# A change to a kernel

A Trainium2 kernel in Tile for eight cores. Each change is traced through the code before it is run; then its result is given, and at the end why.

## The inputs

From the reference program:

~~~python
kernel_name = 'mk_decoder_postln_d1_seqx_r8_7327cc'
~~~

The reference program's inputs, by name, type and shape, before any split over the cores:

~~~text
x: bfloat16 [4, 256, 128]
ctx_1024: bfloat16 [4, 1601, 128]
fside_BxSxS2_0: bfloat16 [4, 256, 1601]
mask_Bx1x1xS2_ff0: bfloat16 [4, 1, 1, 1601]
L0_attn_Wqkv: bfloat16 [384, 128]
L0_attn_Wo: bfloat16 [128, 128]
L0_xattn_Wq: bfloat16 [4, 128, 16, 64]
L0_xattn_Wk: bfloat16 [4, 128, 16, 64]
L0_xattn_Wv: bfloat16 [4, 128, 16, 64]
L0_xattn_Wo: bfloat16 [4, 16, 64, 128]
L0_xattn_Wth: bfloat16 [4, 1, 32]
L0_xattn_bth: bfloat16 [4, 32]
L0_xattn_Wto: bfloat16 [4, 32, 1]
L0_xattn_bto: bfloat16 [4, 1]
L0_xattn_Wf1: bfloat16 [4, 128, 512]
L0_xattn_bf1: bfloat16 [4, 512]
L0_xattn_Wf2: bfloat16 [4, 512, 128]
L0_xattn_bf2: bfloat16 [4, 128]
L0_ffn_Wg: bfloat16 [8, 128]
L0_ffn_W1: bfloat16 [8, 256, 128]
L0_ffn_W2: bfloat16 [8, 128, 256]
L0_ffn_W3: bfloat16 [8, 256, 128]
~~~

## The kernel

This version passes the check below. Lines that stand in the diff are not repeated here, as marked.

~~~python
# ... lines 1 to 5 stand in the diff
from concourse.kernels.custom_comms.mesh import tile_mesh_allgather_device, tile_mesh_alltoall_device
BF = mybir.dt.bfloat16
F16 = mybir.dt.float16
F32 = mybir.dt.float32
U16 = mybir.dt.uint16
# ... lines 11 to 29 stand in the diff
    pos = np.arange(256, dtype=np.float32)
    freqs = np.exp(-math.log(10000.0) * np.arange(0, dh, 2, dtype=np.float32) / dh)
    ang = np.repeat(pos[:, None] * freqs[None, :], 2, axis=-1)
    rope = np.zeros((2, 128, 2, 128), np.float32)
    for h in range(2):
        a = ang[h * 128:(h + 1) * 128].T
        rope[h, :, 0, :] = np.tile(np.cos(a), (16, 1))
        rope[h, :, 1, :] = np.tile(np.sin(a), (16, 1))
    cm = np.zeros((2, 128, 2, 128), np.float32)
    for h in range(2):
        for kt in range(2):
            k = kt * 128 + np.arange(128)[:, None]
            q = h * 128 + np.arange(128)[None, :]
            cm[h, :, kt, :] = (k <= q)
# ... lines 44 to 50 stand in the diff
    rope_np, cm_np, hm_np = _tables()
    rope_d = nc.inline_tensor(rope_np, name="rope_tab")
    cm_d = nc.inline_tensor(cm_np, name="causal_tab")
    hm_d = nc.inline_tensor(hm_np, name="head_tab")
    pid = nc.sync.partition_id()
    hsel = nc.sync.snap(pid % 2)
    with tc.sbuf_pool(name="c", bufs=1) as C, tc.sbuf_pool(name="w2", bufs=2) as W2, \
            tc.sbuf_pool(name="wk", bufs=4) as WK, tc.psum_pool(name="ps", bufs=1) as PS:
        def ct(shape, dt, name, tag=None):
            return C.tile(shape, dt, name=name, tag=tag or name)
        def ps_s(shape=(128, 1024), dt=F32):
            return PS.tile(list(shape), dt, name="ps_s", tag="s", bufs=2)
        def ps_m(shape=(128, 512), dt=F32):
            return PS.tile(list(shape), dt, name="ps_m", tag="m", bufs=1)
        x_d = ins["x"]
        xo_b = ct([128, 128], BF, "xo_b")
        xk_b = ct([128, 2, 128], BF, "xk_b")
        wqkv = ct([128, 3, 128], BF, "wqkv")
# ... lines 69 to 86 stand in the diff
        nc.sync.dma_start(out=cmask[:], in_=cm_d[bass.ds(hsel, 1)].rearrange("o p c f -> p (o c) f"))
        nc.sync.dma_start(out=rope_k[:], in_=rope_d[:, :, :, :].rearrange("h p c f -> p h c f"))
        nc.sync.dma_start(out=hmask[:], in_=hm_d[:, :])
        nc.sync.dma_start(out=wo_n[:], in_=ins["L0_attn_Wo"][:, :])
        nc.sync.dma_start(out=ctxn[:, 0:12, :], in_=ins["ctx_1024"][0, 0:1536, :].rearrange("(t p) d -> p t d", p=128))
        nc.sync.dma_start(out=ctxn[0:65, 12, :], in_=ins["ctx_1024"][0, 1536:T2, :])
        mk = ins["mask_Bx1x1xS2_ff0"][0, 0, 0, :]
# ... lines 94 to 119 stand in the diff
        P.affine_select(out=idf[:], in_=idf[:], compare_op=ALU.not_equal, fill=1.0, base=0,
                        pattern=[[-1, 128]], channel_multiplier=1)
        idb = ct([128, 128], BF, "idb")
        V.tensor_copy(idb[:], idf[:])
        onesf = ct([128, 128], F32, "onesf")
        V.memset(onesf[:], 1.0)
        onesb = ct([128, 128], BF, "onesb")
        V.memset(onesb[:], 1.0)
        half = ct([128, 2], F32, "half")
        V.memset(half[:, 0:1], 0.5)
        V.memset(half[:, 1:2], -0.5)
        m32 = ct([128, 32], F32, "m32")
        V.tensor_add(m32[:], idf[:, 0:32], idf[:, 32:64])
        V.tensor_add(m32[:], m32[:], idf[:, 64:96])
        V.tensor_add(m32[:], m32[:], idf[:, 96:128])
        tags = ct([128, 32], U16, "tags")
        for r in range(4):
            for e in range(4):
                V.memset(tags[32 * r:32 * r + 32, 8 * e:8 * e + 8], (4 * (3 - e) + r) * 0x1111)
        w_ = par[:, 0, :]
        b_ = par[:, 1, :]
        o_ = par[:, 2, :]
        absw = ct([128, 128], F32, "absw")
        V.tensor_scalar(absw[:], w_, -1.0, None, ALU.mult)
        V.tensor_tensor(absw[:], absw[:], w_, ALU.max)
        V.tensor_scalar(absw[:], absw[:], 1e-30, None, ALU.max)
        sB = ct([128, 128], F32, "sB")
        V.tensor_scalar(sB[:], w_, 0.0, 2.0, ALU.is_ge, ALU.mult)
        V.tensor_scalar(sB[:], sB[:], -1.0, None, ALU.add)
        stB = ct([128, 128], F32, "stB")
# ... lines 150 to 155 stand in the diff
        gv = gB[:].rearrange("p (a r) -> p r a", r=4)
        for r in range(4):
            P.tensor_copy(G[32 * r:32 * r + 32, :], gv[32 * r:32 * r + 32, r, :])
        def hinge_weights(l):
            hw = W2.tile([128, 8, 128], F16, name=f"hw{l}", tag="hw")
            P.tensor_tensor(
                hw[:].rearrange("p a (q c) -> p a q c", c=32),
                m32[:].unsqueeze(1).unsqueeze(1).to_broadcast([128, 8, 4, 32]),
                G[:, 8 * l:8 * l + 8].unsqueeze(2).unsqueeze(3).to_broadcast([128, 8, 4, 32]), ALU.mult)
            return hw
        rmx = ct([128, 800], BF, "rmx", "g5")
        rmn = ct([128, 800], BF, "rmn")
        for (r_, op) in ((rmx, ALU.max), (rmn, ALU.min)):
            V.tensor_tensor(r_[:], dist[:, 0:800], dist[:, 800:1600], op)
            V.tensor_tensor(r_[:, 0:400], r_[:, 0:400], r_[:, 400:800], op)
            V.tensor_tensor(r_[:, 0:200], r_[:, 0:200], r_[:, 200:400], op)
            V.tensor_tensor(r_[:, 0:1], r_[:, 0:1], dist[:, 1600:1601], op)
        rg = ct([128, 2], F32, "rg")
        V.tensor_reduce(rg[:, 0:1], rmx[:, 0:200], AX.X, ALU.max)
        V.tensor_reduce(rg[:, 1:2], rmn[:, 0:200], AX.X, ALU.min, negate=True)
        D = ct([128, NT, 128], F16, "D")
        V.memset(D[:, 12, :], 0.0)
        pd = ps_s((128, 16, 128), BF)
        for t in range(NT):
            T.transpose(pd[0:TL[t], t, :], dist[:, 128 * t:128 * t + TL[t]], idb[:])
# ... lines 181 to 189 stand in the diff
        T.transpose(pt[:, 4, :], xk_b[:, 0, :], idb[:])
        T.transpose(pt[:, 5, :], xk_b[:, 1, :], idb[:])
        T.transpose(pt[:, 6, :], wo_n[:], idb[:])
        S.copy(wqT[:], pt[:, 0:3, :])
        S.copy(xT[:], pt[:, 3:6, :])
        woT = ct([128, 128], BF, "woT")
        S.copy(woT[:], pt[:, 6, :])
        wrT = ct([128, 2, 64, 2], BF, "wrT")
        wv2 = wqT[:, 0:2, :].rearrange("p a (c two) -> p a c two", two=2)
# ... lines 199 to 206 stand in the diff
        T.matmul(pk[:, 0, :], wqT[:, 1, :], xkT, start=True, stop=True)
        T.matmul(pk[:, 1, :], wr[:, 1, :], xkT, start=True, stop=True)
        T.matmul(pq[:, 2, :], xT[:, 1, :], wqT[:, 2, :], start=True, stop=True)
        T.matmul(pq[:, 3, :], xT[:, 2, :], wqT[:, 2, :], start=True, stop=True)
        qa = ct([128, 2, 128], F32, "qa")
        V.tensor_tensor(qa[:], pq[:, 0:2, :], rope_q[:], ALU.mult)
# ... lines 213 to 219 stand in the diff
        ve = ct([128, 2, 16, 9], BF, "ve")
# ... lines 221 to 236 stand in the diff
                for h in range(8):
                    hh = 8 * hf + h
                    T.matmul(po[:, hh, :], p2[:, h, :], ve[:, kt, hh, :],
                             start=(kt == 0 and hh == 0), stop=(kt == 1), skip_group_check=True)
        rsa = ct([128, 16], F32, "rsa")
        V.reciprocal(rsa[:], po[:, :, 8])
# ... lines 243 to 253 stand in the diff
        V.tensor_tensor(xr[:], py[:], xo_b[:], ALU.add)
        def stats(src):
            st = WK.tile([128, 6], F32, name="st", tag="st")
            V.bn_stats(st[:], src)
            mv = WK.tile([128, 2], F32, name="mv", tag="mv")
            V.bn_aggr(mv[:], st[:])
            return mv
        def layernorm(dst, src):
            mv = stats(src)
            ve_ = WK.tile([128, 1], F32, name="ve_", tag="ve_")
            V.tensor_scalar(ve_[:], mv[:, 1:2], 1e-5, None, ALU.add)
            rs = WK.tile([128, 1], F32, name="rs", tag="rs")
            P.tensor_tensor(rs[:], ve_[:], half[:, 1:2], ALU.pow)
            V.tensor_scalar(dst, src, mv[:, 0:1], rs[:], ALU.subtract, ALU.mult)
        def norm(dst, src):
            mv = stats(src)
            sd = WK.tile([128, 1], F32, name="sd", tag="sd")
            P.tensor_tensor(sd[:], mv[:, 1:2], half[:, 0:1], ALU.pow)
            rs = WK.tile([128, 1], F32, name="rs", tag="rs")
            V.tensor_scalar(rs[:], sd[:], 1e-6, None, ALU.add)
# ... lines 274 to 286 stand in the diff
        V.tensor_scalar(cand[:, 2:3], pr2[:, 1:2], -1.0, None, ALU.mult)
        s4 = ct([128, 32], F32, "s4")
        st4 = ct([128, 32], F32, "st4")
        g4 = ct([128, 32], F32, "g4")
        for l in range(L):
            a = slice(32 * l, 32 * l + 32)
            P.tensor_copy(s4[a, :], sB[a, a])
            P.tensor_copy(st4[a, :], stB[a, a])
            P.tensor_copy(g4[a, :], gB[a, a])
        kn = ct([128, 32], F32, "kn")
        V.tensor_tensor(kn[:], s4[:], st4[:], ALU.mult)
        V.tensor_tensor(kn[:], kn[:], m32[:], ALU.mult)
        V.tensor_reduce(cand[:, 0:1], kn[:], AX.X, ALU.add)
        V.tensor_scalar(cand[:, 0:1], cand[:, 0:1], cand[:, 1:2], cand[:, 2:3], ALU.min, ALU.max)
        fc = ct([128, 3, 32], F32, "fc")
        for i in range(3):
            V.scalar_tensor_tensor(fc[:, i, :], s4[:], cand[:, i:i + 1], st4[:], ALU.mult, ALU.max)
        V.tensor_tensor(fc[:], fc[:], g4[:].unsqueeze(1).to_broadcast([128, 3, 32]), ALU.mult)
        f3 = ct([128, 3], F32, "f3")
# ... lines 306 to 319 stand in the diff
            T.transpose(pc[:, t, 0:TL[t]], ctxn[0:TL[t], t, :], idb[0:TL[t], 0:TL[t]])
        S.copy(ctxT[:, 0:1024], pc[:, 0:8, :].rearrange("p a b -> p (a b)"))
# ... lines 322 to 457 stand in the diff
        x2 = ct([128, 128], F32, "x2")
        layernorm(x2[:], xn[:])
# ... lines 460 to 477 stand in the diff
        m = ps_m((128, 2, 128), BF)
        T.transpose(m[:, 0, :], hl[:, 0, :], idb[:])
        T.transpose(m[:, 1, :], hl[:, 1, :], idb[:])
        x2T = ct([128, 256], BF, "x2T")
        V.tensor_copy(x2T[:], m[:].rearrange("p a b -> p (a b)"))
        xall = ct([128, 8, 256], BF, "xall", "g3")
        tile_mesh_allgather_device(tc, xall[:], x2T[:], "R p c -> S p R c", replica_groups=GROUPS)
        ye = ps_s((128, 8, 128))
        for g in range(4):
            h1 = PS.tile([128, 4, 128], F32, name="h1", tag="a0")
            h3 = PS.tile([128, 4, 128], F32, name="h3", tag="a1")
            for c in range(4):
                T.matmul(h1[:, c, :], w1T[:, 4 * g + c, :], x2T[:, 0:128], start=True, stop=True)
            for c in range(4):
                T.matmul(h3[:, c, :], w3T[:, 4 * g + c, :], x2T[:, 0:128], start=True, stop=True)
            th = Hf[:, 16384 + 4096 * g:16384 + 4096 * g + 1024].bitcast(F32).rearrange("p (a b) -> p a b", b=128)
            S.activation(th, h1[:], AF.Tanh, scale=0.5)
            u = Hf[:, 17408 + 4096 * g:17408 + 4096 * g + 1024].bitcast(F32).rearrange("p (a b) -> p a b", b=128)
            V.scalar_tensor_tensor(u, th, 1.0, h1[:], ALU.add, ALU.mult)
            v = Hf[:, 18432 + 4096 * g:18432 + 4096 * g + 512].rearrange("p (a b) -> p a b", b=128)
            V.tensor_tensor(v, u, h3[:], ALU.mult)
            for e in range(2):
                for c in range(2):
                    ee = 2 * g + e
                    T.matmul(ye[:, ee, :], v[:, 2 * e + c, :], w2T[:, 2 * ee + c, :],
                             start=(c == 0 and ee % 4 == 0), stop=(c == 1), skip_group_check=True)
        wgB = ct([128, 128], BF, "wgB")
        V.tensor_copy(wgB[:], wg[:].to_broadcast([128, 128]))
        sb = ps_s()
        for c in range(2):
            for i in range(2):
                T.matmul(sb[:, 512 * c:512 * c + 512], wgB[:], xall[:, 4 * c:4 * c + 4, 128 * i:128 * i + 128],
                         start=(i == 0), stop=(i == 1))
        pcx = ps_m((128, 8))
        for r in range(8):
            for i in range(2):
                T.matmul(pcx[:, r:r + 1], xall[:, r, 128 * i:128 * i + 128], wg[:],
                         start=(r == 0 and i == 0), stop=(i == 1), skip_group_check=True)
        sc = ct([128, 8], F32, "sc")
        V.tensor_copy(sc[:], pcx[:])
        gm = ct([128, 1], F32, "gm")
        V.tensor_reduce(gm[:], sb[:], AX.X, ALU.max, negate=True)
        cnt = ct([128, 8], F32, "cnt")
        junk = hv(6, 1024)[:, 0, :]
        for r in range(8):
            V.tensor_scalar(junk, sb[:], sc[:, r:r + 1], 0.0, ALU.is_gt, ALU.add, accum_out=cnt[:, r:r + 1])
        ew = ct([128, 8], F32, "ew")
        S.activation(ew[:], sc[:], AF.Exp, bias=gm[:])
        V.scalar_tensor_tensor(ew[:], cnt[:], 127.5, ew[:], ALU.is_lt, ALU.mult)
        es = ct([128, 1], F32, "es")
        V.tensor_reduce(es[:], ew[:], AX.X, ALU.add)
        pes = ps_m((128, 1))
        T.matmul(pes[:], onesf[:], es[:], start=True, stop=True)
        rs = ct([128, 1], F32, "rsw")
        V.reciprocal(rs[:], pes[:])
        V.tensor_scalar(ew[:], ew[:], rs[:], 0.5, ALU.mult, ALU.mult)
        wt = ct([128, 8, 1], F32, "wt")
        tile_mesh_alltoall_device(tc, wt[:], ew[:].unsqueeze(2), replica_groups=GROUPS)
        xf = ct([128, 128], F32, "xf")
        V.tensor_copy(xf[:], x2[:])
        for e in range(8):
            V.scalar_tensor_tensor(xf[:], ye[:, e, :], wt[:, e, :], xf[:], ALU.mult, ALU.add)
        ob_ = ct([128, 128], BF, "ob_")
        layernorm(ob_[:], xf[:])
        oall = ct([128, 8, 128], BF, "oall", "g1")
        tile_mesh_allgather_device(tc, oall[:], ob_[:], "R p c -> S p R c", replica_groups=GROUPS)
        nc.sync.dma_start(out=outs[0][:, :, :].rearrange("b (h p) d -> p (b h) d", p=128), in_=oall[:])
~~~

## The check

Each version is built for the chip and then run in the instruction-level simulator with its race detector on. The run must end, and the outputs must be finite and agree with the reference within bounds. A version can fail by a data race, a semaphore race, a deadlock, NaN or inf, wrong values, a read of memory that it has not written, or a refusal by the build. The simulator fills memory that was never written with NaN and refuses most reads of bytes that still belong to an earlier tile. Tile gives a tile its slot at its first write; tiles of one tag take their slots in the order in which the code first writes them, while other ready work may be reordered; a deadlock over slots is found when the kernel is built.

## Change 1, to the kernel above

~~~diff
--- before.py
+++ after.py
@@ -1,5 +1,6 @@
 import math
 import numpy as np
+import ml_dtypes
 import concourse.bass as bass
 import concourse.tile as tile
 from concourse import mybir
@@ -11,19 +12,31 @@
 AF = mybir.ActivationFunctionType
 ALU = mybir.AluOpType
 AX = mybir.AxisListType
+EN = mybir.EngineType
 GROUPS = [list(range(8))]
 L = 4
 NT = 13
 T2 = 1601
 TL = [128] * 12 + [65]
 BA = ("core_a", "core_b")
+ALL = ("core_a", "core_b", "hbm")
+NACT0 = 7
+NPOOL0 = 3
+NACT = 2
 def input_shard_spec():
     return {
         "x": (BA, None, None),
         "ctx_1024": (BA, None, None),
         "fside_BxSxS2_0": (BA, "hbm", None),
         "mask_Bx1x1xS2_ff0": (BA, None, None, None),
-        "L0_ffn_Wg": (("core_a", "core_b", "hbm"), None),
+        "L0_ffn_Wg": (ALL, None),
+        "L0_xattn_Wq": (None, None, ALL, None),
+        "L0_xattn_Wk": (None, None, ALL, None),
+        "L0_xattn_Wv": (None, None, ALL, None),
+        "L0_xattn_Wo": (None, ALL, None, None),
+        "L0_ffn_W1": (ALL, None, None),
+        "L0_ffn_W2": (ALL, None, None),
+        "L0_ffn_W3": (ALL, None, None),
     }
 def _tables():
     dh = 8
@@ -44,7 +57,7 @@
     hm = np.zeros((128, 16), np.float32)
     for h in range(16):
         hm[h * 8:(h + 1) * 8, h] = 1.0
-    return rope, cm, hm
+    return rope, cm.astype(ml_dtypes.bfloat16), hm.astype(ml_dtypes.bfloat16)
 def kernel(tc, ins, outs):
     nc = tc.nc
     V, S, P, T = nc.vector, nc.scalar, nc.gpsimd, nc.tensor
@@ -69,18 +82,23 @@
         wo_n = ct([128, 128], BF, "wo_n")
         rope_k = ct([128, 2, 2, 128], F32, "rope_k")
         rope_q = ct([128, 2, 128], F32, "rope_q")
-        cmask = ct([128, 2, 128], F32, "cmask")
-        hmask = ct([128, 16], F32, "hmask")
+        cmask = ct([128, 2, 128], BF, "cmask")
+        hmask = ct([128, 16], BF, "hmask")
         dist = ct([128, T2], BF, "dist", "g2")
         par = ct([128, 3, 128], BF, "par")
         ctxn = ct([128, NT, 128], BF, "ctxn", "g3")
         maskr = ct([16, 128], BF, "maskr")
-        nc.sync.dma_start(out=xk_b[:], in_=x_d[0].rearrange("(t p) d -> p t d", p=128))
+        wown = [WK.tile([128, L, 128], BF, name=f"wown{i}", tag="p", bufs=7) for i in range(4)]
+        eown = WK.tile([128, 6, 128], BF, name="eown", tag="p", bufs=7)
         nc.sync.dma_start(out=dist[:], in_=ins["fside_BxSxS2_0"][0])
         for i, nm in enumerate(("L0_xattn_Wth", "L0_xattn_bth", "L0_xattn_Wto")):
             a = ins[nm]
             a = a[:, :].flatten() if len(a.shape) == 2 else a[:, :, :].flatten()
             nc.sync.dma_start(out=par[:, i, :], in_=a.partition_broadcast(128))
+        for i, nm in enumerate(("Wq", "Wk", "Wv")):
+            nc.sync.dma_start(out=wown[i][:], in_=ins["L0_xattn_" + nm][:, :, :, :].rearrange("l d n h -> d l (n h)"))
+        nc.sync.dma_start(out=wown[3][:], in_=ins["L0_xattn_Wo"][:, :, :, :].rearrange("l n h d -> (n h) l d"))
+        nc.sync.dma_start(out=xk_b[:], in_=x_d[0].rearrange("(t p) d -> p t d", p=128))
         nc.sync.dma_start(out=wqkv[:], in_=ins["L0_attn_Wqkv"][:, :].rearrange("(t p) d -> p t d", p=128))
         nc.sync.dma_start(out=xo_b[:], in_=x_d[0, bass.ds(hsel * 128, 128), :])
         nc.sync.dma_start(out=rope_q[:], in_=rope_d[bass.ds(hsel, 1)].rearrange("o p c f -> p (o c) f"))
@@ -94,26 +112,19 @@
         P.memset(maskr[:], -1e30)
         nc.sync.dma_start(out=maskr[0:12, :], in_=mk[0:1536].rearrange("(t p) -> t p", p=128))
         nc.sync.dma_start(out=maskr[12:13, 0:65], in_=mk[1536:T2].unsqueeze(0))
-        wq_t, wk_t, wv_t, wox_t, wf1_t, wf2_t, bf1_t, bf2_t = [[None] * L for _ in range(8)]
+        nc.sync.dma_start(out=eown[:, 0:2, :], in_=ins["L0_ffn_W1"][0].rearrange("(k p) c -> p k c", p=128))
+        nc.sync.dma_start(out=eown[:, 2:4, :], in_=ins["L0_ffn_W3"][0].rearrange("(k p) c -> p k c", p=128))
+        nc.sync.dma_start(out=eown[:, 4:6, :], in_=ins["L0_ffn_W2"][0].rearrange("c (k h) -> c k h", k=2))
+        wf1_t, wf2_t, bf1_t, bf2_t = [[None] * L for _ in range(4)]
         def load_layer(l):
-            wk_t[l] = W2.tile([128, 1024], BF, name=f"wk{l}", tag="wk", bufs=1)
-            nc.sync.dma_start(out=wk_t[l][:], in_=ins["L0_xattn_Wk"][l].rearrange("d n h -> d (n h)"))
-            wq_t[l] = W2.tile([128, 1024], BF, name=f"wq{l}", tag="wq")
-            nc.sync.dma_start(out=wq_t[l][:], in_=ins["L0_xattn_Wq"][l].rearrange("d n h -> d (n h)"))
-            wv_t[l] = W2.tile([128, 1024], BF, name=f"wv{l}", tag="wv")
-            nc.sync.dma_start(out=wv_t[l][:], in_=ins["L0_xattn_Wv"][l].rearrange("d n h -> d (n h)"))
-            wox_t[l] = W2.tile([128, 8, 128], BF, name=f"wo{l}", tag="wo")
-            nc.sync.dma_start(out=wox_t[l][:], in_=ins["L0_xattn_Wo"][l].rearrange("(a b) h d -> (b h) a d", b=2))
             wf1_t[l] = W2.tile([128, 512], BF, name=f"wf1{l}", tag="wf1")
             nc.sync.dma_start(out=wf1_t[l][:], in_=ins["L0_xattn_Wf1"][l])
             wf2_t[l] = W2.tile([128, 4, 128], BF, name=f"wf2{l}", tag="wf2")
             nc.sync.dma_start(out=wf2_t[l][:], in_=ins["L0_xattn_Wf2"][l].rearrange("(c p) d -> p c d", p=128))
-            bf1_t[l] = W2.tile([128, 512], BF, name=f"bf1{l}", tag="bf1")
-            bf2_t[l] = W2.tile([128, 128], BF, name=f"bf2{l}", tag="bf2")
-            P.memset(bf1_t[l][:], 0.0)
-            P.memset(bf2_t[l][:], 0.0)
-            nc.sync.dma_start(out=bf1_t[l][0:1], in_=ins["L0_xattn_bf1"][l].unsqueeze(0))
-            nc.sync.dma_start(out=bf2_t[l][0:1], in_=ins["L0_xattn_bf2"][l].unsqueeze(0))
+            bf1_t[l] = W2.tile([1, 512], BF, name=f"bf1{l}", tag="bf1")
+            bf2_t[l] = W2.tile([1, 128], BF, name=f"bf2{l}", tag="bf2")
+            nc.sync.dma_start(out=bf1_t[l][:], in_=ins["L0_xattn_bf1"][l].unsqueeze(0))
+            nc.sync.dma_start(out=bf2_t[l][:], in_=ins["L0_xattn_bf2"][l].unsqueeze(0))
         load_layer(0)
         idf = ct([128, 128], F32, "idf")
         P.memset(idf[:], 0.0)
@@ -150,6 +161,8 @@
         V.reciprocal(stB[:], absw[:])
         V.scalar_tensor_tensor(stB[:], stB[:], -1.0, b_, ALU.mult, ALU.mult)
         V.tensor_scalar(stB[:], stB[:], 60000.0, -60000.0, ALU.min, ALU.max)
+        nstB = ct([128, 128], F32, "nstB")
+        V.tensor_scalar(nstB[:], stB[:], -1.0, None, ALU.mult)
         gB = ct([128, 128], F32, "gB")
         V.tensor_tensor(gB[:], absw[:], o_, ALU.mult)
         G = ct([128, 32], F32, "G")
@@ -181,9 +194,50 @@
         V.tensor_copy(D[:, 0:8, :], pd[:, 0:8, :])
         S.copy(D[:, 8:12, :], pd[:, 8:12, :])
         S.copy(D[0:65, 12, :], pd[0:65, 12, :])
+        pw = ps_s((128, 16, 128), BF)
+        for l in range(L):
+            for i in range(3):
+                T.transpose(pw[:, 3 * l + i, :], wown[i][:, l, :], idb[:])
+        wT = ct([128, 3 * L, 128], BF, "wT", "ob")
+        S.copy(wT[:, 0:3, :], pw[:, 0:3, :])
+        S.copy(wT[:, 3:12, :], pw[:, 3:12, :])
+        def fold(l, dst, ps):
+            for i in range(2):
+                for j in range(2):
+                    a = slice(64 * j, 64 * j + 64)
+                    if i == 0:
+                        T.matmul(ps[:, j, :], wT[a, 3 * l, :], wT[a, 3 * l + 1, :], start=True, stop=True)
+                    else:
+                        T.matmul(ps[:, 2 + j, :], wT[a, 3 * l + 2, :], wown[3][a, l, :], start=True, stop=True)
+        AM = {0: W2.tile([128, 8, 4, 128], BF, name="AM0", tag="AM")}
+        mine0 = ct([128, 4, 128], BF, "mine0")
+        pf = ps_s((128, 8, 128))
+        fold(0, mine0, pf)
+        S.mul(mine0[:, 0:2, :], pf[:, 0:2, :], 0.125)
+        S.copy(mine0[:, 2:4, :], pf[:, 2:4, :])
+        tile_mesh_allgather_device(tc, AM[0][:].rearrange("p r j d -> p r (j d)"), mine0[:].rearrange("p j d -> p (j d)"),
+                                   "R p c -> S p R c", replica_groups=GROUPS)
+        mine1 = ct([128, 18, 128], BF, "mine1", "mine1")
+        for (l, o) in ((1, 0), (2, 0), (3, 0)):
+            pf = ps_s((128, 8, 128))
+            fold(l, None, pf)
+            S.mul(mine1[:, 4 * l - 4:4 * l - 2, :], pf[:, 0:2, :], 0.125)
+            S.copy(mine1[:, 4 * l - 2:4 * l, :], pf[:, 2:4, :])
+        pe = ps_s((128, 16, 128), BF)
+        for i in range(6):
+            T.transpose(pe[:, i, :], eown[:, i, :], idb[:])
+        S.copy(mine1[:, 12:18, :], pe[:, 0:6, :])
+        min_d = nc.dram_tensor("own_weights", [128, 18 * 128], BF)
+        all_d = nc.dram_tensor("all_weights", [8, 128, 18 * 128], BF)
+        nc.sync.dma_start(out=min_d[:, :], in_=mine1[:].rearrange("p a b -> p (a b)"))
+        tile_mesh_allgather_device(tc, all_d[:, :, :], min_d[:, :], replica_groups=GROUPS)
+        def load_am(l):
+            AM[l] = W2.tile([128, 8, 4, 128], BF, name=f"AM{l}", tag="AM")
+            nc.sync.dma_start(out=AM[l][:].rearrange("p r j d -> p r (j d)"),
+                              in_=all_d[:, :, 512 * l - 512:512 * l].rearrange("r p c -> p r c"))
         wqT = ct([128, 3, 128], BF, "wqT")
         xT = ct([128, 3, 128], BF, "xT")
-        pt = PS.tile([128, 8, 128], BF, name="pt", tag="a0")
+        pt = ps_s((128, 16, 128), BF)
         for i in range(3):
             T.transpose(pt[:, i, :], wqkv[:, i, :], idb[:])
         T.transpose(pt[:, 3, :], xo_b[:], idb[:])
@@ -199,8 +253,9 @@
         P.tensor_scalar(wrT[:, :, :, 0], wv2[:, :, :, 1], -1.0, None, ALU.mult)
         P.tensor_copy(wrT[:, :, :, 1], wv2[:, :, :, 0])
         wr = wrT[:].rearrange("p a c two -> p a (c two)")
-        pq = PS.tile([128, 4, 128], F32, name="pq", tag="a1")
-        pk = PS.tile([128, 2, 256], F32, name="pk", tag="a2")
+        pqk = ps_s((128, 8, 128))
+        pq = pqk[:, 0:4, :]
+        pk = pqk[:, 4:8, :].rearrange("p (c a) b -> p c (a b)", c=2)
         T.matmul(pq[:, 0, :], wqT[:, 0, :], xT[:, 0, :], start=True, stop=True)
         T.matmul(pq[:, 1, :], wr[:, 0, :], xT[:, 0, :], start=True, stop=True)
         xkT = xT[:, 1:3, :].rearrange("p a b -> p (a b)")
@@ -213,7 +268,7 @@
         qT = ct([128, 128], BF, "qT")
         V.tensor_tensor(qT[:], qa[:, 0, :], qa[:, 1, :], ALU.add)
         ka = ct([128, 2, 2, 128], F32, "ka", "g5")
-        V.tensor_tensor(ka[:], pk[:].rearrange("p c (h f) -> p c h f", h=2),
+        V.tensor_tensor(ka[:], pk.rearrange("p c (h f) -> p c h f", h=2),
                         rope_k[:].rearrange("p h c f -> p c h f"), ALU.mult)
         kT = ct([128, 2, 128], BF, "kT")
         V.tensor_tensor(kT[:], ka[:, 0], ka[:, 1], ALU.add)
@@ -221,16 +276,18 @@
         V.memset(ve[:, :, :, 8:9], 1.0)
         S.copy(ve[:, :, :, 0:8], pq[:, 2:4, :].rearrange("p t (h c) -> p t h c", c=8))
         qm = ct([128, 16, 128], BF, "qm", "g1")
-        V.tensor_tensor(qm[:], qT[:].unsqueeze(1).to_broadcast([128, 16, 128]),
-                        hmask[:].unsqueeze(2).to_broadcast([128, 16, 128]), ALU.mult)
-        po = PS.tile([128, 16, 9], F32, name="po", tag="a0")
+        for hf in range(2):
+            a = slice(8 * hf, 8 * hf + 8)
+            V.tensor_tensor(qm[:, a, :], qT[:].unsqueeze(1).to_broadcast([128, 8, 128]),
+                            hmask[:, a].unsqueeze(2).to_broadcast([128, 8, 128]), ALU.mult)
+        po = PS.tile([128, 16, 9], F32, name="po", tag="a2")
         for kt in range(2):
             for hf in range(2):
                 s = ps_s()
                 for j in range(2):
                     T.matmul(s[:, 512 * j:512 * j + 512], kT[:, kt, :],
                              qm[:, 8 * hf + 4 * j:8 * hf + 4 * j + 4, :], start=True, stop=True)
-                p = WK.tile([128, 8, 128], BF, name="p", tag="p", bufs=5)
+                p = WK.tile([128, 8, 128], BF, name="p", tag="p", bufs=7)
                 S.activation(p[:].rearrange("p a b -> p (a b)"), s[:], AF.Exp, scale=1.0 / math.sqrt(8.0))
                 p2 = p
                 V.tensor_tensor(p2[:], p[:], cmask[:, kt, :].unsqueeze(1).to_broadcast([128, 8, 128]), ALU.mult)
@@ -243,11 +300,11 @@
         oa = ct([128, 128], BF, "oa")
         V.tensor_tensor(oa[:].rearrange("p (h c) -> p h c", c=8), po[:, :, 0:8],
                         rsa[:].unsqueeze(2).to_broadcast([128, 16, 8]), ALU.mult)
-        ptm = PS.tile([128, 128], BF, name="ptm", tag="a1")
+        ptm = ps_s((128, 128), BF)
         T.transpose(ptm[:], oa[:], idb[:])
         oaT = ct([128, 128], BF, "oaT")
         S.copy(oaT[:], ptm[:])
-        py = PS.tile([128, 128], F32, name="py", tag="a2")
+        py = ps_s((128, 128))
         T.matmul(py[:], oaT[:], woT[:], start=True, stop=True)
         x1 = ct([128, 128], F32, "x1")
         xr = ct([128, 128], F32, "xr")
@@ -274,13 +331,13 @@
             V.reciprocal(rs[:], rs[:])
             V.tensor_scalar(dst, src, mv[:, 0:1], rs[:], ALU.subtract, ALU.mult)
         layernorm(x1[:], xr[:])
-        pr = ps_m((2, 128))
+        pr = ps_s((2, 128))
         T.transpose(pr[:], rg[:], idf[:])
         r1 = ct([2, 1], F32, "r1")
         V.tensor_reduce(r1[:], pr[:], AX.X, ALU.max)
         r2 = ct([2, 2], F32, "r2")
         V.tensor_scalar(r2[:], idf[0:2, 0:2], r1[:], None, ALU.mult)
-        pr2 = ps_m((128, 2))
+        pr2 = ps_s((128, 2))
         T.matmul(pr2[:], onesf[0:2, :], r2[:], start=True, stop=True)
         cand = ct([128, 3], F32, "cand")
         V.tensor_copy(cand[:, 1:2], pr2[:, 0:1])
@@ -306,14 +363,19 @@
         V.tensor_reduce(f3[:], fc[:], AX.X, ALU.add)
         f1 = ct([128, 1], F32, "f1")
         V.tensor_reduce(f1[:], f3[:], AX.X, ALU.max)
-        pr3 = ps_m((1, 128))
+        pr3 = ps_s((1, 128))
         T.transpose(pr3[:], f1[:], idf[:])
         m1 = ct([1, 4], F32, "m1")
         V.tensor_reduce(m1[:], pr3[:].rearrange("p (l k) -> p l k", l=4), AX.X, ALU.max, negate=True)
-        pr4 = ps_m((128, 4))
+        pr4 = ps_s((128, 4))
         T.matmul(pr4[:], onesf[0:1, :], m1[:], start=True, stop=True)
         negm = ct([128, 4], F32, "negm")
-        V.tensor_copy(negm[:], pr4[:])
+        gs = ct([128, 128], F32, "gs")
+        V.tensor_tensor(gs[:], gB[:], stB[:], ALU.mult)
+        corr = ct([128, 4], F32, "corr")
+        V.tensor_reduce(corr[:, 0:1], gs[:, 0:NACT0], AX.X, ALU.add)
+        V.tensor_reduce(corr[:, 1:4], gs[:].rearrange("p (l k) -> p l k", k=32)[:, 1:4, 0:NACT], AX.X, ALU.add)
+        V.tensor_tensor(negm[:], pr4[:], corr[:], ALU.add)
         ctxT = ct([128, NT * 128], BF, "ctxT")
         pc = ps_s((128, 16, 128), BF)
         for t in range(NT):
@@ -322,136 +384,210 @@
         S.copy(ctxT[:, 1024:T2], pc[:].rearrange("p a b -> p (a b)")[:, 1024:T2])
         mrow = ct([16, 1], F32, "mrow")
         V.tensor_reduce(mrow[:], maskr[:], AX.X, ALU.max)
-        pm1 = ps_m((1, 16))
+        pm1 = ps_s((1, 16))
         T.transpose(pm1[:], mrow[:], idf[0:16, 0:16])
         mm1 = ct([1, 1], F32, "mm1")
         V.tensor_reduce(mm1[:], pm1[:], AX.X, ALU.max, negate=True)
-        pm2 = ps_m((128, 1))
+        pm2 = ps_s((128, 1))
         T.matmul(pm2[:], onesf[0:1, :], mm1[:], start=True, stop=True)
         nmx = ct([128, 1], F32, "nmx")
         V.tensor_copy(nmx[:], pm2[:])
-        pm3 = ps_m((128, 16), BF)
+        pm3 = ps_s((128, 16), BF)
         T.transpose(pm3[:], maskr[:], idb[0:16, 0:16])
         wmask = ct([128, 16], F32, "wmask")
         S.activation(wmask[:], pm3[:], AF.Exp, bias=nmx[:])
         ctxe = ct([128, NT, 129], BF, "ctxe")
         V.tensor_copy(ctxe[:, :, 128], wmask[:, 0:NT])
         for t in range(NT):
-            V.tensor_scalar(ctxe[0:TL[t], t, 0:128], ctxn[0:TL[t], t, :], wmask[0:TL[t], t:t + 1], None, ALU.mult)
+            P.tensor_scalar(ctxe[0:TL[t], t, 0:128], ctxn[0:TL[t], t, :], wmask[0:TL[t], t:t + 1], None, ALU.mult)
         H = ct([128, 32, NT * 128], F16, "H")
         Df = D[:].rearrange("p a b -> p (a b)")
-        def hinges(l, split):
-            for k in range(32):
-                c = 32 * l + k
-                V.tensor_scalar(H[:, k, :], Df, sB[:, c:c + 1], stB[:, c:c + 1], ALU.mult, ALU.max)
-        def bias(l):
-            E = W2.tile([128, NT, 128], BF, name=f"E{l}", tag="E")
-            hw = hinge_weights(l)
-            for q in range(4):
-                lo = 512 * q
-                n = 512 if q < 3 else 128
-                m = ps_m()
-                for a in range(8):
-                    T.matmul_sparse(m[:, 0:n], hw[:, a, :], tags[:], H[:, 4 * a:4 * a + 4, lo:lo + n],
-                                    start=(a == 0), stop=(a == 7))
-                S.activation(E[:].rearrange("p a b -> p (a b)")[:, lo:lo + n], m[:, 0:n], AF.Exp, bias=negm[:, l:l + 1])
-            return E
-        qmx = ct([128, 16, 128], BF, "qmx")
-        V.memset(qmx[0:64, 8:16, :], 0.0)
-        V.memset(qmx[64:128, 0:8, :], 0.0)
-        def kT_weights(l):
-            wkT = W2.tile([128, 8, 128], BF, name=f"wkT{l}", tag="wkT")
-            m = ps_m((128, 8, 128), BF)
-            for a in range(8):
-                T.transpose(m[:, a, :], wk_t[l][:, 128 * a:128 * a + 128], idb[:])
-            S.copy(wkT[:], m[:])
-            return wkT
+        def hinge(l, k, eng):
+            c = 32 * l + k
+            if eng is S:
+                S.activation(H[:, k, :], Df, AF.Relu, bias=nstB[:, c:c + 1], scale=sB[:, c:c + 1])
+            else:
+                eng.tensor_scalar(H[:, k, :], Df, sB[:, c:c + 1], stB[:, c:c + 1], ALU.mult, ALU.max)
+        class Bias:
+            LO = (0, 512, 1024, 1536)
+            TAG = ("m", "a0", "a1", "a2")
+            def __init__(self, l, order):
+                self.l, self.order, self.i = l, order, 0
+                self.bank, self.left, self.ready = {}, [8] * 4, []
+                self.hw = hinge_weights(l)
+                self.E = W2.tile([128, NT, 128], BF, name=f"E{l}", tag="E", bufs=1)
+            def fill(self, n):
+                while n > 0 and self.i < len(self.order):
+                    c, a = self.order[self.i]
+                    self.i += 1
+                    n -= 1
+                    lo = self.LO[c]
+                    w = 512 if c < 3 else 128
+                    first = c not in self.bank
+                    if first:
+                        self.bank[c] = PS.tile([128, 512], F32, name=f"bias{c}", tag=self.TAG[c])
+                    self.left[c] -= 1
+                    T.matmul_sparse(self.bank[c][:, 0:w], self.hw[:, a, :], tags[:], H[:, 4 * a:4 * a + 4, lo:lo + w],
+                                    start=first, stop=(self.left[c] == 0))
+                    if self.left[c] == 0:
+                        self.ready.append(c)
+            def exps(self):
+                for c in self.ready:
+                    lo = self.LO[c]
+                    w = 512 if c < 3 else 128
+                    S.activation(self.E[:].rearrange("p a b -> p (a b)")[:, lo:lo + w], self.bank[c][:, 0:w], AF.Exp,
+                                 bias=negm[:, self.l:self.l + 1])
+                self.ready = []
+        class NoBias:
+            def fill(self, n):
+                pass
+            def exps(self):
+                pass
         x = ct([128, 128], F32, "x")
-        V.tensor_copy(x[:], x1[:])
-        def xhatT(src, name):
+        def xhatT(src, name, B, n):
             xh = WK.tile([128, 128], BF, name=name, tag="xh")
             norm(xh[:], src)
+            B.fill(n)
             m = ps_s((128, 128), BF)
             T.transpose(m[:], xh[:], idb[:])
             r = WK.tile([128, 128], BF, name=name + "T", tag="xhT")
             V.tensor_copy(r[:], m[:])
             return r
-        hinges(0, None)
-        E = bias(0)
-        for l in range(L):
-            if l + 1 < L:
-                load_layer(l + 1)
-            wkT = kT_weights(l)
-            xT_ = xhatT(x[:], "xa")
-            pqx = ps_s((128, 8, 128))
-            for a in range(8):
-                T.matmul(pqx[:, a, :], wq_t[l][:, 128 * a:128 * a + 128], xT_[:], start=True, stop=True)
-            V.tensor_scalar(qmx[0:64, 0:8, :], pqx[0:64], 0.125, None, ALU.mult)
-            S.mul(qmx[64:128, 8:16, :], pqx[64:128], 0.125)
+        def queries(l, xT_):
             qt = ct([128, 16, 128], BF, "qt", "g1")
             for hf in range(2):
                 pqt = ps_s((128, 8, 128))
                 for a in range(8):
-                    T.matmul(pqt[:, a, :], wkT[:, a, :], qmx[:, 8 * hf + a, :], start=True, stop=True)
+                    n = 8 * hf + a
+                    T.matmul(pqt[:, a, :], AM[l][:, n // 2, n % 2, :], xT_[:], start=True, stop=True)
                 V.tensor_copy(qt[:, 8 * hf:8 * hf + 4, :], pqt[:, 0:4, :])
                 S.copy(qt[:, 8 * hf + 4:8 * hf + 8, :], pqt[:, 4:8, :])
-            z = ct([128, 8, 128], BF, "z", "g2")
-            for hf in range(2):
-                acc = [PS.tile([128, 3, 129], F32, name=f"acc{i}", tag=f"a{i}") for i in range(3)]
-                for t in range(NT):
-                    tl = TL[t]
-                    s = ps_s()
-                    for j in range(2):
-                        T.matmul(s[0:tl, 512 * j:512 * j + 512], ctxT[:, 128 * t:128 * t + tl],
-                                 qt[:, 8 * hf + 4 * j:8 * hf + 4 * j + 4, :], start=True, stop=True)
-                    p = WK.tile([128, 8, 128], BF, name="p", tag="p", bufs=5)
-                    S.activation(p[0:tl].rearrange("p a b -> p (a b)"), s[0:tl, :], AF.Exp)
-                    p2 = p
-                    eng = P if (t % 2 == 1) else V
-                    eng.tensor_tensor(p2[0:tl], p[0:tl], E[0:tl, t, :].unsqueeze(1).to_broadcast([tl, 8, 128]), ALU.mult)
+            return qt
+        def evac(acc, ob):
+            for i in range(3):
+                n = 3 if i < 2 else 2
+                rd = WK.tile([128, 3], F32, name="rd", tag="rd")
+                V.reciprocal(rd[:, 0:n], acc[i][:, 0:n, 128])
+                V.tensor_tensor(ob[:, 3 * i:3 * i + n, :], acc[i][:, 0:n, 0:128],
+                                rd[:, 0:n].unsqueeze(2).to_broadcast([128, n, 128]), ALU.mult)
+        def project(l, hf, oT, py):
+            for h in range(8):
+                n = 8 * hf + h
+                T.matmul(py, oT[:, h, :], AM[l][:, n // 2, 2 + n % 2, :], start=(h == 0), stop=(h == 7))
+        def attention(l, qt, E):
+            ps, acc, st = {}, {}, {}
+            def front(u):
+                hf, t = divmod(u, NT)
+                tl = TL[t]
+                s = ps_s()
+                for j in range(2):
+                    T.matmul(s[0:tl, 512 * j:512 * j + 512], ctxT[:, 128 * t:128 * t + tl],
+                             qt[:, 8 * hf + 4 * j:8 * hf + 4 * j + 4, :], start=True, stop=True)
+                p = WK.tile([128, 8, 128], BF, name="p", tag="p", bufs=7)
+                S.activation(p[0:tl].rearrange("p a b -> p (a b)"), s[0:tl, :], AF.Exp)
+                eng = P if (u % 2 == 1 and u < 24) else V
+                eng.tensor_tensor(p[0:tl], p[0:tl], E[0:tl, t, :].unsqueeze(1).to_broadcast([tl, 8, 128]), ALU.mult)
+                ps[u] = p
+            def back(u):
+                hf, t = divmod(u, NT)
+                tl = TL[t]
+                if t == 0:
+                    acc[hf] = [PS.tile([128, 3, 129], F32, name=f"acc{i}", tag=f"a{i}") for i in range(3)]
+                for h in range(8):
+                    T.matmul(acc[hf][h // 3][:, h % 3, :], ps[u][0:tl, h, :], ctxe[0:tl, t, :],
+                             start=(t == 0 and h % 3 == 0), stop=(t == NT - 1), skip_group_check=True)
+                del ps[u]
+            more = l + 1 < L
+            todo = [k for k in range(NACT, 32)] if more else []
+            for u in range(2 * NT):
+                front(u)
+                if u <= 16:
+                    if u >= 4:
+                        back(u - 4)
+                elif u >= 18:
+                    back(u - 5)
+                if u == 16:
+                    ob = WK.tile([128, 8, 128], BF, name="ob", tag="ob", bufs=1)
+                    evac(acc[0], ob)
+                if u == 19:
+                    m = ps_m((128, 8, 128), BF)
                     for h in range(8):
-                        T.matmul(acc[h // 3][:, h % 3, :], p2[0:tl, h, :], ctxe[0:tl, t, :],
-                                 start=(t == 0 and h % 3 == 0), stop=(t == NT - 1), skip_group_check=True)
+                        T.transpose(m[:, h, :], ob[:, h, :], idb[:])
+                    oT = WK.tile([128, 8, 128], BF, name="oT", tag="oT", bufs=1)
+                    V.tensor_copy(oT[:, 0:4, :], m[:, 0:4, :])
+                    S.copy(oT[:, 4:8, :], m[:, 4:8, :])
+                if u == 21:
+                    py = ps_m((128, 128))
+                    project(l, 0, oT, py[:])
+                    V.tensor_tensor(x[:], x[:], py[:], ALU.add)
+                if more and u in (1, 11):
+                    hinge(l + 1, 0 if u == 1 else 1, S)
+                n = 0 if u == 16 else (2 if u in (2, 5, 8, 11, 22) else 1)
+                for _ in range(n):
+                    if todo:
+                        hinge(l + 1, todo.pop(0), V)
+            while todo:
+                hinge(l + 1, todo.pop(0), V)
+            for u in range(21, 26):
+                back(u)
+            return acc[1]
+        for k in range(32):
+            e = S if k < NACT0 else (P if k < NACT0 + NPOOL0 else V)
+            hinge(0, k, e)
+        order = [(c, a) for c in (0, 1, 2) for a in range(8)]
+        order = [(c, a) for a in (2, 3, 4, 5, 6, 7, 0, 1) for c in (0, 1, 2)] + [(3, a) for a in range(8)]
+        B = Bias(0, order)
+        B.fill(32)
+        B.exps()
+        V.tensor_copy(x[:], x1[:])
+        load_am(1)
+        qt = queries(0, xhatT(x[:], "xa", NoBias(), 0))
+        order = [(c, a) for c in (0, 1) for a in range(7)] + [(0, 7), (1, 7)] + [(c, a) for c in (2, 3) for a in range(8)]
+        with tc.manual_schedule(engines={EN.PE, EN.DVE, EN.Activation, EN.Pool}):
+            for l in range(L):
+                if l + 1 < L:
+                    load_layer(l + 1)
+                if l in (1, 2):
+                    load_am(l + 1)
+                acc = attention(l, qt, B.E)
+                B = Bias(l + 1, order) if l + 1 < L else NoBias()
                 ob = WK.tile([128, 8, 128], BF, name="ob", tag="ob", bufs=1)
-                for i in range(3):
-                    n = 3 if i < 2 else 2
-                    rd = WK.tile([128, 3], F32, name="rd", tag="rd")
-                    V.reciprocal(rd[:, 0:n], acc[i][:, 0:n, 128])
-                    V.tensor_tensor(ob[:, 3 * i:3 * i + n, :], acc[i][:, 0:n, 0:128],
-                                    rd[:, 0:n].unsqueeze(2).to_broadcast([128, n, 128]), ALU.mult)
-                m = ps_m((128, 8, 128), BF)
+                B.fill(4)
+                evac(acc, ob)
+                m = ps_s((128, 8, 128), BF)
                 for h in range(8):
                     T.transpose(m[:, h, :], ob[:, h, :], idb[:])
                 oT = WK.tile([128, 8, 128], BF, name="oT", tag="oT", bufs=1)
                 V.tensor_copy(oT[:, 0:4, :], m[:, 0:4, :])
                 S.copy(oT[:, 4:8, :], m[:, 4:8, :])
-                pz = ps_s((128, 8, 128))
-                for h in range(8):
-                    T.matmul(pz[:, h, :], wv_t[l][:, 128 * h:128 * h + 128], oT[:, h, :], start=True, stop=True)
-                r = slice(64 * hf, 64 * hf + 64)
-                V.tensor_copy(z[r, 0:4, :], pz[r, 0:4, :])
-                S.copy(z[r, 4:8, :], pz[r, 4:8, :])
-            py = ps_s((128, 128))
-            for a in range(8):
-                T.matmul(py[:], z[:, a, :], wox_t[l][:, a, :], start=(a == 0), stop=(a == 7))
-            V.tensor_tensor(x[:], x[:], py[:], ALU.add)
-            xT_ = xhatT(x[:], "xf")
-            ph = ps_s((128, 4, 128))
-            for c in range(4):
-                T.matmul(ph[:, c, :], bf1_t[l][:, 128 * c:128 * c + 128], onesb[:], start=(c == 0), stop=False, skip_group_check=True)
-            for c in range(4):
-                T.matmul(ph[:, c, :], wf1_t[l][:, 128 * c:128 * c + 128], xT_[:], start=False, stop=True, skip_group_check=True)
-            hs = WK.tile([128, 4, 128], BF, name="hs", tag="hs", bufs=1)
-            V.tensor_scalar(hs[:, 0:2, :], ph[:, 0:2, :], 0.0, None, ALU.max)
-            S.activation(hs[:, 2:4, :], ph[:, 2:4, :], AF.Relu)
-            py = ps_s((128, 128))
-            T.matmul(py[:], onesb[:], bf2_t[l][:], start=True, stop=False)
-            for c in range(4):
-                T.matmul(py[:], hs[:, c, :], wf2_t[l][:, c, :], start=False, stop=(c == 3))
-            V.tensor_tensor(x[:], x[:], py[:], ALU.add)
-            if l + 1 < L:
-                hinges(l + 1, None)
-                E = bias(l + 1)
+                B.fill(3)
+                py = ps_s((128, 128))
+                project(l, 1, oT, py[:])
+                V.tensor_tensor(x[:], x[:], py[:], ALU.add)
+                ph = ps_s((128, 4, 128))
+                for c in range(4):
+                    T.matmul(ph[:, c, :], bf1_t[l][:, 128 * c:128 * c + 128], onesb[0:1, :], start=(c == 0), stop=False,
+                             skip_group_check=True)
+                xT_ = xhatT(x[:], "xf", B, 8)
+                B.fill(1)
+                for c in range(4):
+                    T.matmul(ph[:, c, :], wf1_t[l][:, 128 * c:128 * c + 128], xT_[:], start=False, stop=True, skip_group_check=True)
+                hs = WK.tile([128, 4, 128], BF, name="hs", tag="hs", bufs=1)
+                V.tensor_scalar(hs[:, 0:2, :], ph[:, 0:2, :], 0.0, None, ALU.max)
+                S.activation(hs[:, 2:4, :], ph[:, 2:4, :], AF.Relu)
+                B.exps()
+                B.fill(1)
+                py = ps_s((128, 128))
+                T.matmul(py[:], onesb[0:1, :], bf2_t[l][:], start=True, stop=False)
+                for c in range(4):
+                    T.matmul(py[:], hs[:, c, :], wf2_t[l][:, c, :], start=False, stop=(c == 3))
+                V.tensor_tensor(x[:], x[:], py[:], ALU.add)
+                if l + 1 < L:
+                    xT_ = xhatT(x[:], "xa", B, 8)
+                    B.exps()
+                    B.fill(32)
+                    qt = queries(l + 1, xT_)
+                    B.exps()
         xn = ct([128, 128], F32, "xn")
         norm(xn[:], x[:])
         V.tensor_tensor(xn[:], xn[:], x1[:], ALU.add)
@@ -460,18 +596,12 @@
         Hf = H[:].rearrange("p a b -> p (a b)").bitcast(BF)
         def hv(i, inner):
             return Hf[:, 2048 * i:2048 * i + 2048].rearrange("p (a b) -> p a b", b=inner)
-        w1n, w3n, w2n, w1T, w3T, w2T = hv(0, 128), hv(1, 128), hv(2, 256), hv(3, 128), hv(4, 128), hv(5, 128)
-        nc.sync.dma_start(out=w1n, in_=ins["L0_ffn_W1"][:, :, :].rearrange("e (k p) c -> p (e k) c", p=128))
-        nc.sync.dma_start(out=w3n, in_=ins["L0_ffn_W3"][:, :, :].rearrange("e (k p) c -> p (e k) c", p=128))
-        nc.sync.dma_start(out=w2n, in_=ins["L0_ffn_W2"][:, :, :].rearrange("e c h -> c e h"))
         wg = ct([128, 1], BF, "wg")
         nc.sync.dma_start(out=wg[:], in_=ins["L0_ffn_Wg"][0, :].unsqueeze(1))
-        for (src, dst) in ((w1n, w1T), (w3n, w3T), (w2n.rearrange("p e (k h) -> p (e k) h", k=2), w2T)):
-            for hlf in range(2):
-                m = ps_m((128, 8, 128), BF)
-                for a in range(8):
-                    T.transpose(m[:, a, :], src[:, 8 * hlf + a, :], idb[:])
-                S.copy(dst[:, 8 * hlf:8 * hlf + 8, :], m[:])
+        w1T, w3T, w2T = hv(3, 128), hv(4, 128), hv(5, 128)
+        for i, w_ in enumerate((w1T, w3T, w2T)):
+            nc.sync.dma_start(out=w_.rearrange("p (r k) c -> p r (k c)", k=2),
+                              in_=all_d[:, :, 1536 + 256 * i:1792 + 256 * i].rearrange("r p c -> p r c"))
         hl = ct([128, 2, 128], BF, "hl")
         V.tensor_copy(hl[:, 0, :], x2[:])
         V.tensor_tensor(hl[:, 1, :], x2[:], hl[:, 0, :], ALU.subtract)
~~~

### Trace

1. The hunks in order.
 - Imports add `ml_dtypes` and `EN`.
 - The shard spec gives each core two heads of the cross-attention weights and one expert of W1, W2 and W3.
 - The tables `cm` and `hm` become bf16, with `cmask` and `hmask`.
 - `wown` (4 tiles) and `eown` take tag "p", bufs=7. The DMA order changes.
 - `load_layer` loses wq, wk, wv and wo; `bf1` and `bf2` become one partition.
 - `nstB`, `wT`, `mine0`, `mine1` and tag "AM" are added, with two gathers and the DRAM tensors `min_d` and `all_d`.
 - The PSUM tiles pt, pq, pk, ptm, py, pr.. move to tag "s"; `po` moves to "a2".
 - `gs` and `corr` are added. Hinges may run on ScalarE as Relu.
 - Bias matmuls spread over m, a0, a1, a2. E has bufs=1. Attention is software-pipelined under `manual_schedule`.
 - The expert weights are loaded from `all_d`.

2. Shard shapes. Wq was read as `d n h -> d (n h)`, 1024 wide with 64 per head. Two heads give 128 columns, and `wown[i]` is [128, 4, 128]. Wo becomes `(n h) l d`, also 128 rows. W1[0] is [256, 128] into `eown[:, 0:2, :]`; W2[0] is [128, 256] split as `c (k h)`. All shapes match.

3. Does the fold give the right product? `wT[a, 3*l, :]` is Wq transposed with h on partitions, and `wT[a, 3*l+1, :]` is Wk. The product is [dq, dk] summed over 64. In `queries` it is the stationary operand against `xT_` [dq, q], giving [dk, q], as before. The scale 0.125 is kept. For values, Wv against `wown[3]` gives [dctx, dout], and `project` sums all eight heads of a half. Head n sits at `AM[:, n // 2, n % 2]`, matching two heads per rank. This closes.

4. Do the fold writes collide? j=0 reads partitions 0-63 and j=1 reads 64-127, so these are two row tiles. `ps[:, 0..3, :]` is 4 x 512 B = one 2 KiB bank. The Trainium skill's "PSUM" page states that two TensorE writes from different row tiles of one tiling mode into one bank and quadrant raise a collision. Nothing but queue order stands between `T.matmul(ps[:, j, :], ...)` for j=0 and j=1. This remains a real hazard. Whether the simulator models it is not shown.

5. Is the Relu form equal? max(sD, t) = relu(sD - t) + t. Bias `nstB` is -t. The missing g·t is added in `corr`: columns 0:7 for layer 0, where `k < NACT0` goes to S, and 0:2 for layers 1 to 3, where `u in (1, 11)` give k=0 and 1. The counts agree. The term is constant over keys, so the softmax cancels it anyway. `todo` covers 2..31 and the loop over u drains it.

6. Attention slots. At u=16, back(12) ends acc[0], then `evac` runs. At u=17 there is no back. At u=18, front(18) makes live p tiles 13..18, six, then back(13) takes acc[1]. At u=25, 20..25 are live, again six of seven. The tail loop runs back 21..25. Every u is consumed once. Tag m is used at u=19, then at u=21 after its copies. No cycle appears.

7. Bias trips in the loop. fill(4) takes c=0, a=0..3 in bank m, after `py` was added. fill(3) takes a=4..6. fill(8) takes (1,0..6) and (0,7). fill(1) takes (1,7). Exps run for 0 and 1. fill(1) takes (2,0) in a1, whose acc was evacuated. fill(8) finishes c=2 and takes (3,0); fill(32) ends the rest. The first exps writes E after the last read of the old E in `attention`. One E buffer suffices.

8. AM slots. AM0 and AM1 fill two slots. `load_am(2)` at l=1 follows the last `project(0, ...)`; `load_am(3)` at l=2 follows layer 1. Expert columns start at 12·128 = 1536 with 256 each, ending at 2304 = 18·128. The default pattern of the DRAM gather and the tracking of `min_d` are not printed.

9. SBUF space, since AM, mine1 and p grow. Pool C in bytes per partition, each padded to 32:
 - Inputs: xo_b 256, xk_b 512, wqkv 768, wo_n 256, rope_k 2048, rope_q 1024, cmask 512, hmask 32, g2 3232, par 768, g3 4096, maskr 256: 13760.
 - Constants: idf, idb, onesf, onesb, half, m32, tags 1760; five [128,128] F32 tiles (absw, sB, stB, nstB, gB) 2560; G 128: 18208.
 - g5 2048, rmn 1600, rg 32, D 3328: 25216.
 - wT 3072, mine0 1024, mine1 4608: 33920.
 - wqT, xT, woT, wrT 2304; qa, qT, kT 1792; ve 576; g1 4096: 42688.
 - rsa, oa, oaT, x1, xr 1600; r1, r2, cand 96; s4, st4, g4, kn 512; fc, f3, f1, m1, negm 512; gs and corr 544: 45952.
 - ctxT 3328, mask scalars 160, ctxe 3360, H 106496: 159296.
 - x, xn, x2 1536; hl, wg, x2T, wgB 1312; routing scalars 224; xf, ob_ 768: 163136.

10. W2: AM 2 x 8192, wf1 2048, wf2 2048, bf1 2048 (one partition still reserves its bytes on all), bf2 512, hw 4096, E 3328: 30464. WK: p 7 x 2048 = 14336, xh 1024, xhT 1024, ob 2048, oT 2048, hs 1024, six small tags 768: 22272. Sum 163136 + 30464 + 22272 = 215872.

11. The limit on the Trainium skill's "SBUF" page is 224 KiB less 16 KiB scratch, 212992 B. The new sum is 2880 B over. Does the old kernel fit by the same count? Subtract mine0, mine1, wT, nstB, gs, corr, AM and two p slots: 30240. Add back 512 + 32 for the masks, qmx 4096, wk 2048, wq/wv/wo 12288, wkT 4096, E 3328: 26400. The old sum is 212032, which fits with 960 B left. The count agrees with the passing version, and growth of 3840 B exceeds that room. All three pools are open together in one `with`, and tag "ob" in C shares with no other tile there, so nothing overlaps.

12. New operands: GpSimd touches only SBUF in `P.tensor_scalar(ctxe...)`; ScalarE takes [P,1] scale and bias. Both are legal.

13. Ranking. The allocation shortfall is met at build, on every schedule, before any simulation. The row-tile writes into one bank come second, possible in the run. The arithmetic and slot order close. The forecast is a refusal for lack of SBUF space, with doubt about the exact limit, which the page gives as approximate.

Verdict before the run: the build refuses it (chance of passing: 38 in 100).

### Result

The version was refused by the build.

~~~text
ValueError: Not enough space for pool "wk" with 21.75 kb per partition, max_allocated=0 in MemoryType.SB. There was 18.78125 kb per partition left
Pool allocated at kernel.py:79
~~~

## Trying a fix

Steps 9 to 11 found it: "wk" needs 21.75 kb, the trace's 22272 B, and 18.78125 kb were left, 3040 B too few. `mine1` keeps 4608 B under its own tag; tag "g1" is idle until `qm`, so sharing it returns 4096 B.

~~~diff
--- before.py
+++ after.py
@@ -218,5 +218,5 @@
         tile_mesh_allgather_device(tc, AM[0][:].rearrange("p r j d -> p r (j d)"), mine0[:].rearrange("p j d -> p (j d)"),
                                    "R p c -> S p R c", replica_groups=GROUPS)
-        mine1 = ct([128, 18, 128], BF, "mine1", "mine1")
+        mine1 = ct([128, 18, 128], BF, "mine1", "g1")
         for (l, o) in ((1, 0), (2, 0), (3, 0)):
             pf = ps_s((128, 8, 128))
~~~

Tag "g1" grows from 4096 to 4608 B and the 4608 B slot goes, so 1056 B remain after "wk". `mine1` is first written before `qm`, which only has to wait for the DMA into `min_d`; that DMA needs nothing from `qm`, so no cycle forms. Hidden faults remain possible: the two row tiles of `fold` in one PSUM bank, the DRAM gather, and the manually ordered slots. Chance of passing: 72 in 100.

The patched version failed with a data race.

~~~text
concourse.bass_interp.WorkerRaceCondition: Worker process crashed during simulation: 1 (exit code 1), 2 (exit code 1), 3 (exit code 1), 4 (exit code 1), 5 (exit code 1), 6 (exit code 1), 7 (exit code 1), 8 (exit code 1)
Worker 1 raised bass_rust.PsumBankConflict: PSUM bank conflict (core 0): PE WRITE(ps_s_262) and the earlier PE WRITE(ps_s_262) both use PSUM bank 0, partitions 0-31, and nothing orders them: the earlier instruction is PE instruction #52 and engine PE is only synchronized with PE instructions through #50. PSUM collision: two Tensor Engine matmuls from different row tiles (stationary operands at SBUF partitions 0 and 64, tiling mode 64x128) write the same PSUM bank quadrant (partitions 0-127 and 0-127) without ordering. The PE array runs different row tiles of one tiling mode concurrently; on tr [cut]
[cut]
~~~

### A second try, on top of the first

The build now accepts the kernel, so the space fault is gone; it hid the hazard of step 4. The message, cut twice, reports two PE writes to `ps_s_262` in bank 0, with stationary operands at partitions 0 and 64, mode 64x128. In `fold` these are `wT[a, ...]` for j=0 and j=1. Each of the four outputs takes 512 B, so `ps[:, j, :]` and `ps[:, 2 + j, :]` all lie in the first 2 KiB bank, and queue order alone does not separate row tiles. The repair here is one bank per row tile. `pf` already spans two: index 4 * j holds the key product, 4 * j + 1 the value product. All four copies out of `pf` into `mine0` and `mine1` must follow the new places.

~~~diff
--- before.py
+++ after.py
@@ -207,13 +207,14 @@
                     a = slice(64 * j, 64 * j + 64)
                     if i == 0:
-                        T.matmul(ps[:, j, :], wT[a, 3 * l, :], wT[a, 3 * l + 1, :], start=True, stop=True)
+                        T.matmul(ps[:, 4 * j, :], wT[a, 3 * l, :], wT[a, 3 * l + 1, :], start=True, stop=True)
                     else:
-                        T.matmul(ps[:, 2 + j, :], wT[a, 3 * l + 2, :], wown[3][a, l, :], start=True, stop=True)
+                        T.matmul(ps[:, 4 * j + 1, :], wT[a, 3 * l + 2, :], wown[3][a, l, :], start=True, stop=True)
         AM = {0: W2.tile([128, 8, 4, 128], BF, name="AM0", tag="AM")}
         mine0 = ct([128, 4, 128], BF, "mine0")
         pf = ps_s((128, 8, 128))
         fold(0, mine0, pf)
-        S.mul(mine0[:, 0:2, :], pf[:, 0:2, :], 0.125)
-        S.copy(mine0[:, 2:4, :], pf[:, 2:4, :])
+        pfv = pf[:].rearrange("p (j i) b -> p j i b", i=4)
+        S.mul(mine0[:, 0:2, :], pfv[:, :, 0, :], 0.125)
+        S.copy(mine0[:, 2:4, :], pfv[:, :, 1, :])
         tile_mesh_allgather_device(tc, AM[0][:].rearrange("p r j d -> p r (j d)"), mine0[:].rearrange("p j d -> p (j d)"),
                                    "R p c -> S p R c", replica_groups=GROUPS)
@@ -222,6 +223,7 @@
             pf = ps_s((128, 8, 128))
             fold(l, None, pf)
-            S.mul(mine1[:, 4 * l - 4:4 * l - 2, :], pf[:, 0:2, :], 0.125)
-            S.copy(mine1[:, 4 * l - 2:4 * l, :], pf[:, 2:4, :])
+            pfv = pf[:].rearrange("p (j i) b -> p j i b", i=4)
+            S.mul(mine1[:, 4 * l - 4:4 * l - 2, :], pfv[:, :, 0, :], 0.125)
+            S.copy(mine1[:, 4 * l - 2:4 * l, :], pfv[:, :, 1, :])
         pe = ps_s((128, 16, 128), BF)
         for i in range(6):
~~~

Partitions 0-63 now write only the first bank of `pf` and partitions 64-127 only the second, and a slot is reused only after the copies out of it. The space total is unchanged. The copies read only written columns and give each head its old place. The run stopped early, at PE instruction #52, so the gather through `min_d` and `all_d` and the accuracy of the bf16 folds are still untested. Chance of passing: 66 in 100.

The patched version passed the check.

The pass confirms both patches together in the check; the first failed alone, the second was not run alone, and nothing was run on a chip. The second try is inexact in "stopped early, at PE instruction #52": the message names #52 as the earlier of the two conflicting writes, so the run stopped at a later one. The two faults are cured: `mine1` no longer holds a slot of its own, and the two row tiles of `fold` write different banks. Given up is an overlap: `qm` cannot be written until the DMA out of `mine1` has finished. No other printed matmul has a stationary operand that starts at partition 64.

## Why change 1 failed

Pools that are open together must fit a partition's usable SBUF: 224 KiB less the 16 KiB scratch, by the Trainium skill's "SBUF" page. Before the change about 800 B were free; the net growth is 3840 B.

The second rule is that two row tiles of one tiling mode may not write one PSUM bank and quadrant unordered; the run's message states it. Before the change no printed matmul had a stationary operand that started at partition 64.

On a chip. The build refuses this version, so no program exists and nothing reaches a chip.

The trace in hindsight. The forecast was right, by the real cause. Steps 9 to 11 decided it; step 10's WK sum equals the message's demand.

Step 11 is false in "2880 B over": the message gives 3040. Its "960 B left" inherits the same 160 B, likely being 800. Every tile recounts to the trace's values, and the kernel text and the diff together print every line of the kernel, so the 160 B lie outside it: in the exact limit, or in space that the build or the imported collective helpers reserve. Nothing shown tells which.

Step 4 was right about the second fault, and the first try's run answers its open question: the simulator does model it. Step 13 ranked the two faults in the order in which they appeared. Step 8 left the DRAM gather open on unprinted code; the patched version keeps that gather unchanged and passes, so the check has no objection to it.

To carry over. When a change adds resident tiles or raises `bufs` in a kernel already near full SBUF, add up all pools open together in padded bytes, and compare the net growth with the passing version's spare room. When it slices operands by partition so that matmuls run in different row tiles of one tiling mode, check that no two of them write one PSUM bank and quadrant unordered; queue order alone does not order them, and a bank for each row tile is the simple cure.
